# A change to a kernel

A Trainium2 kernel in raw Bass. Each change is traced through the code before it is run; then its result is given, and at the end why.

## The inputs

From the reference program:

~~~python
kernel_name = 'mk_recurrent_d1_jaxref_r8_3ea9d3'
~~~

The reference program's inputs, by name, type and shape:

~~~text
L0_attn_x: float32 [4, 512, 128]
L0_attn_Wq: float32 [8, 128, 128]
L0_attn_Wk: float32 [8, 128, 128]
L0_attn_Wv: float32 [8, 128, 128]
L0_ffn_ln_g: float32 [128]
L0_ffn_ln_b: float32 [128]
L0_ffn_w_qkv: float32 [3072, 128]
L0_ffn_w_lo: float32 [128, 1024]
L0_ffn_rt_q: float32 [2, 128]
L0_ffn_rt_kv: float32 [2, 128]
L0_ffn_qnorm_g: float32 [2, 128]
L0_ffn_cnorm_g: float32 [2, 128]
L0_ffn_null_kv: float32 [2, 2, 16, 1, 64]
L0_ffn_w_q: float32 [2, 1024, 128]
L0_ffn_w_kv: float32 [2, 2048, 128]
L0_ffn_w_out: float32 [2, 128, 1024]
~~~

## The kernel

This version passes the check below. Parts that the changes do not touch are left out, as marked.

~~~python
from contextlib import ExitStack
import numpy as np
import concourse.bass as bass
from concourse import mybir
P = 128
B, N, D = 4, 512, 128
BLK = N // P
NB = B * BLK
HA = 8
DH = 64
H = 16
PAIRS = H // 2
W = 64
NW = N // W
ON_ACT = (3, 4)
WQ = NW - 1
G = 2
NQ, NKV = 32, 128
NITER = 20
CTX = N - W
KV_W0 = 2
KV_SETS = WQ - KV_W0
KV_ROWS = KV_SETS * B * G
Q_ROWS = WQ * B * G
RT_ROWS = 64 + G * B
Q_AT = 64
NEG = -1.0e30
TAKEN = -3.0e38
EPS = [max(4.0 * 0.7**i, 0.03) for i in range(NITER + 1)]
LOWEST = -87.33655
SCALE = DH**-0.5
UNITS = 4
F32 = mybir.dt.float32
BF16 = mybir.dt.bfloat16
ALU = mybir.AluOpType
ACT = mybir.ActivationFunctionType
AX = mybir.AxisListType
def kv_row(w, g, b):
    return (w - KV_W0) * G * B + g * B + b
def q_row(w, g, b):
    return w * G * B + g * B + b
def shape_constants():
# ... lines 43 to 50 left out
    c["cos"] = np.tile(cos.T, (P // (DH // 2), 1))
    c["sin"] = np.tile(sin.T, (P // (DH // 2), 1))
    q, odd = np.arange(P)[:, None] % W, np.arange(P)[:, None] // W == 1
    col = np.arange(BLK * P)[None, :]
    k, i, late = col % W, col // P, col % P // W == 1
# ... lines 56 to 74 left out
    c["eps"] = np.tile(np.stack([1.0 / e, e]).astype(f)[None], (P, 1, 1))
    c["iota"] = np.tile(np.arange(1, CTX + 1, dtype=f), (P, 1))
# ... lines 77 to 85 left out
CONSTS = ["ident", "causal", "cos", "sin", "window", "rmask", "rinvk", "half", "eps", "iota", "base", "own", "fold"]
def build(nc, dram, out):
    ctx = ExitStack()
    with ctx:
        def sb(name, shape, dt=F32):
            return ctx.enter_context(nc.sbuf_tensor(name, shape, dt))
        def sem(name):
            return ctx.enter_context(nc.semaphore(name))
# ... lines 94 to 101 left out
        causal = sb("causal", [P, P])
# ... lines 103 to 124 left out
        NK = sb("NK", [P, G, H])
        NKT = sb("NKT", [H, G, D])
        NV = sb("NV", [H, G, D])
        gscr = sb("gscr", [P, D])
        RS = sb("RS", [P, CTX])
        RU = sb("RU", [P, CTX])
        RE = sb("RE", [P, CTX])
# ... lines 132 to 139 left out
        xrows = nc.dram_tensor("xrows", (B * N, D), F32, kind="Internal").ap()
# ... lines 141 to 144 left out
        EARLY = 14848
        early = sb("early", [P, EARLY])
        STAGE = 13824
        stage = sb("stage", [P, STAGE])
        def part(region, at, shape):
            size = int(np.prod(shape))
            names = "abcdef"[:len(shape)]
            v = region[:, at:at + size]
            if len(shape) == 1:
                return v, at + size
            spec = f"p ({' '.join(names)}) -> p {' '.join(names)}"
            return v.rearrange(spec, **{n: s for n, s in zip(names, shape)}), at + size
# ... lines 157 to 192 left out
        vN, o = part(stage, o, [2, BLK, D])
        simA, o = part(stage, o, [2, 3, N])
        assert o <= before_routed, o
        end_of_a = o
# ... lines 197 to 246 left out
        ps = ctx.enter_context(nc.psum_tensor("ps", [P, 8, N], F32))
# ... lines 248 to 284 left out
        v_in = sem("v_in")
        sc_out = sem("sc_out")
        relu_in = sem("relu_in")
        diag_in = sem("diag_in")
        pv_done = sem("pv_done")
        sT_in = sem("sT_in")
# ... lines 291 to 350 left out
        N_CONST = 2 + 5 + 1
        N_LATE = len(CONSTS) - 1 - 5 + 3
        def at_least(eng, s, n):
            if not isinstance(n, int) or n > 0:
                eng.wait_ge(s, n)
        def sweep(eng, n, body):
            body(0, True, False)
            with eng.Fori(1, n - 1) as i:
                body(i, False, False)
            body(n - 1, False, True)
        def sequences(eng, body):
            body(0, 0, 0, None)
            for g in range(G):
                if g > 0:
                    body(g, 0, g * B, (g - 1, B - 1, g * B - 1))
                with eng.Fori(1, B) as b:
                    body(g, b, b + g * B, (g, b - 1, b + (g * B - 1)))
        LAST = (G - 1, B - 1, G * B - 1)
        A_STEPS = [[(m, m * P, m * P, (m + 1) * P) for m in range(BLK)],
                   [(0, 0, P, N), (2, 3 * P, 3 * P, N)],
                   [(1, 0, 2 * P, N)]]
        block = ctx.enter_context(nc.Block())
        J_GA, J_XNT, J_WV, J_XLNT, J_END = 0, 2, 6, 8, 12
        STEP_HEADS = NITER // UNITS
        NU = B * PAIRS
        NG = NU // 2
        PLACED = 2 * 2 * 16
        W2C_LATE = 8
        W2C_IN_A = 8 - W2C_LATE
        W_NULL, W_W2C = 2 * UNITS, 2 * UNITS + 1
        @block.sync
        def _(sp):
            xv = dram["x"].rearrange("b (k p) d -> p (b k) d", p=P)
            def load_x(b):
                sp.dma_start(x[:, b * BLK:(b + 1) * BLK, :], xv[:, b * BLK:(b + 1) * BLK, :]).then_inc(s_x[b], 16)
            def load_scores(half8):
                heads = slice(HA // 2 * half8, HA // 2 * (half8 + 1))
                sp.dma_start(aq[:, heads, :], dram["Wq"][heads].rearrange("h e d -> e h d")).then_inc(s_wa[half8], 16)
                sp.dma_start(ak[:, heads, :], dram["Wk"][heads].rearrange("h e d -> e h d")).then_inc(s_wa[half8], 16)
# ... lines 390 to 399 left out
            sp.dma_start(lnb[:], dram["ln_b"]).then_inc(s_const, 16)
            early_tiles = {"rmask": rmask, "causal": causal, "rinvk": rinvk, "half": half, "eps": eps}
            for name, t in early_tiles.items():
                sp.dma_start(t[:], dram[name]).then_inc(s_const, 16)
# ... lines 404 to 419 left out
            def place(j, qk, a):
                sp.wait_ge(rot_in, 2 * (2 * j + qk + 1))
                for f in range(2):
                    for h in range(2):
                        at, to = W * a + DH // 2 * h, DH * h + DH // 2 * f
                        sp.dma_start(qkT[to:to + DH // 2, j % 2, qk, a, :],
                                     rot[at:at + DH // 2, qk, f, :]).then_inc(qk_placed[qk][a], 16)
# ... lines 427 to 442 left out
        def _(pool):
# ... lines 444 to 453 left out
            def diagonal(at, column):
                return pool.tensor_copy(flat[:, at:at + (B - 1) * (RT_ROWS + 1) + 1:RT_ROWS + 1],
                                        column.broadcast_to([P, B]))
            for w in range(KV_W0, WQ):
                for g in range(G):
                    diagonal(kv_row(w, g, 0), rtk[:, g:g + 1])
            for g in range(G):
                last = diagonal(Q_AT + g * B, rtq[:, g:g + 1])
            last.then_inc(s_rt, 1)
            pool.wait_ge(prep_in, J_GA + 2)
            def head(h):
                at_least(pool, y_out, 4 * h)
                pool.tensor_copy(gscr[:], GA[:, h, :]).then_inc(g_loaded, 1)
            head(0)
            pool.wait_ge(s_late, 16 * N_LATE)
            for i, t in enumerate((nkb, nvb)):
                for hf in range(2):
                    rows = slice(hf * DH, (hf + 1) * DH)
                    pool.drain()
                    for g in range(G):
                        flat = t[rows, g].rearrange("p a b -> p (a b)")
                        last = pool.tensor_copy(flat[:, hf::H + 2], nkv[rows, i, g, :])
            last.then_inc(s_null, 1)
            pool.drain()
            pool.tensor_copy(windowb[:], windowf[:]).then_inc(s_bf, 1)
# ... lines 479 to 500 left out
            def shifted(u):
                pool.wait_ge(vB_in, u + 1)
                if u >= 2:
                    pool.wait_ge(ax_out, 2 * (u - 1))
                pool.tensor_copy(vS[0:W, u % 2], vB[0:W, u % 2])
                pool.drain()
                pool.tensor_copy(vS[W:P, u % 2, 1:BLK], vB[W:P, u % 2, 0:BLK - 1]).then_inc(vS_in, 1)
                pool.drain()
            def pick_columns(b):
                if b == 0:
                    pool.wait_ge(qcode_in, 1)
                for j in range(BLK):
                    for g in range(G):
                        r = g * B + b
                        t = pool.tensor_scalar(OHQ[:, b * BLK + j, g * W:(g + 1) * W], iota[:, 0:W],
                                               qcode[:, j, r:r + 1], None, ALU.is_equal)
                t.then_inc(ohq_in, 1)
            def gather(g, b, k):
                at = kv_row(k + 1, g, b)
                pool.indirect_dma_start(XF[:, (1 - g) * B + b, k - 1, :], None, xrows,
                                        bass.IndirectOffsetOnAxis(ap=chosen[:, at:at + 1], axis=0)).then_inc(gathered[g * B + b], 16)
# ... lines 522 to 544 left out
            def fetch(g, b, k):
                it = g * B + b
                at_least(pool, cax_out, (it - 1) * WQ + k + 2)
                pool.tensor_copy(XN[:, k, :], xhat[:, b * BLK, :] if k == 0 else
                                 XF[:, (1 - g) * B + b, k - 1, :]).then_inc(xn_in, 1)
            pool.wait_ge(roped, NU)
            for g in range(G):
                for b in range(B):
                    it = g * B + b
                    pool.wait_ge(gathered[it], 16 * KV_SETS)
                    for k in range(KV_SETS + 1):
                        fetch(g, b, k)
                        if 1 <= it <= B and k > 0:
                            gather(1, it - 1, k)
                    if it == 0:
# ... lines 560 to 567 left out
        def _(pe):
            def bank(i, n=1):
                return ps[:, i] if n == 1 else ps[:, i:i + n]
            def job(k):
                at_least(pe, prep_in, k - 3)
                return bank(4 + k % 4)
            def product(to, j, lhs, rhs):
                for k in range(4):
                    h = 8 * (j // 2) + 2 * k + j % 2
                    rows = slice(DH * (h % 2), DH * (h % 2 + 1))
                    t = pe.matmul(to[:, k * D:(k + 1) * D], lhs[rows, h // 2, :], rhs[rows, h // 2, :],
                                  start=True, stop=True)
                return t
# ... lines 581 to 615 left out
            def clear_sums(b):
                pe.matmul(bank(b), identb[:], zerob[:], start=True, stop=False)
            clear_sums(0)
            def a_y(h, b, jobs=0):
                u = 4 * h + b
                pe.wait_ge(g_loaded, h + 1)
                at_least(pe, v_in, u)
                if jobs:
                    pe.wait_ge(w_in, min(jobs, W_W2C + W2C_IN_A))
                pe.matmul(bank(7), gscr[:], xnT[:, b, :], start=True, stop=True).then_inc(y_out, 1)
            def a_v(h, b):
                u = 4 * h + b
                pe.wait_ge(y_in, u + 1)
                for k in range(BLK):
                    t = pe.matmul(ps[:, 7, k * D:(k + 1) * D], xnT[:, b, k * P:(k + 1) * P],
                                  wvT[:, bass.ds(h, 1), :].rearrange("p o d -> p (o d)"), start=True, stop=True)
                t.then_inc(v_out, 1)
            def a_scores(h, b, s):
                u = 4 * h + b
                if s == 0:
                    pe.wait_ge(y_in, u + 1)
                if s == 0:
                    at_least(pe, diag_in, u)
                else:
                    at_least(pe, relu_in, 2 * u + s - 2)
                for m, at, q0, q1 in A_STEPS[s]:
                    t = pe.matmul(ps[:, 4 + s, at:at + q1 - q0], xnT[:, b, m * P:(m + 1) * P],
                                  yT[:, b % 2, q0:q1], start=True, stop=True)
                t.then_inc(sc_out, 1)
            def a_sums(h, b, s):
                u = 4 * h + b
                if s == 0:
                    pe.wait_ge(v_in, u + 1)
                    pe.wait_ge(diag_in, u + 1)
                else:
                    pe.wait_ge(relu_in, 2 * u + s)
                for m, at, q0, q1 in A_STEPS[s]:
                    t = pe.matmul(ps[:, b, q0:q1], vN[:, b % 2, m, :], simA[:, b % 2, s, at:at + q1 - q0],
                                  start=False, stop=False, skip_group_check=True)
                return t
            def weights(job, prior):
                pe.wait_ge(v_in, prior)
                at_least(pe, w_in, job)
                if job == W_NULL:
                    pe.wait_ge(s_wc, 32)
                    pe.wait_ge(s_wo, 32)
                    pe.wait_ge(s_null, 1)
                    for p in range(PAIRS):
                        for i, (null, w) in enumerate(((nkb, cq), (nkb, cq), (nvb, co), (nvb, co))):
                            g = i % G
                            t = pe.matmul(ps[NQ * i:NQ * i + H, 7, 0:P], null[:, g, p, :], w[:, g * PAIRS + p, :],
                                          start=(p == 0), stop=(p == PAIRS - 1))
                            if p == PAIRS - 1 and i < 3:
                                t.then_inc(nulls_out, 1)
                else:
                    t = product(bank(7), job - W_W2C, cv, co)
                t.then_inc(w_out, 1)
            def score_weights(job, prior):
                pe.wait_ge(v_in, prior)
                at_least(pe, w_in, job)
                if job == 0:
                    pe.wait_ge(s_wc, 32)
# ... lines 678 to 685 left out
            def close(b):
                pe.matmul(bank(b), identb[:], zerob[:], start=False, stop=True).then_inc(pv_done, 1)
            def b_project(s):
                j, qk = divmod(s, 2)
                b, p = divmod(2 * j, PAIRS)
                if s > 0:
                    pe.wait_ge(roped, s)
                for f in range(2):
                    t = pe.matmul(bank(f), wqk[:, qk, f, p // 2, :], xlnT[:, b, :], start=True, stop=True)
                t.then_inc(qk_out, 1)
            a_y(0, 0)
            a_v(0, 0)
            def head(h, first, last):
                for b in range(UNITS):
                    nh, nb = (h, b + 1) if b < UNITS - 1 else (h + 1, 0)
                    more = not (last and b == UNITS - 1)
                    at = W_W2C + 2 * b
                    jobs = (at, at + 1) if last and 2 * b < W2C_IN_A else ()
                    ready = (0, 4, 6, 8)[b] if first else 0
                    a_scores(h, b, 0)
                    if b > 0:
                        a_sums(h, b - 1, 2)
                    elif not first:
                        a_sums(h - 1, UNITS - 1, 2)
                    if last and b > 0:
                        close(b - 1)
                    if not more:
                        pe.wait_ge(s_wq, 1)
                        pe.wait_ge(sT_in, 2)
                        b_project(0)
                    if more:
                        a_y(nh, nb, ready if first else at if last and b > 0 else W_NULL + 1)
                    a_scores(h, b, 1)
                    if more and (jobs or first):
                        a_v(nh, nb)
                    if first and b == 1:
                        pe.wait_ge(logits_in, 1)
                    if first and b > 0:
                        clear_sums(b)
                    a_sums(h, b, 0)
                    if first:
                        if b == 0:
                            score_weights(0, prior=4 * h + b + 2)
                    elif jobs and more:
                        weights(jobs[0], prior=4 * h + b + 2)
                    elif more:
                        a_v(nh, nb)
                    a_scores(h, b, 2)
                    a_sums(h, b, 1)
                    if jobs and more:
                        weights(jobs[1], prior=4 * h + b + 2)
                    if first and b < UNITS - 1:
                        score_weights(2 * b + 2, prior=4 * h + b + 2)
                    if first and b == UNITS - 1:
                        weights(W_NULL, prior=4 * h + b + 2)
            sweep(pe, HA, head)
            b_project(1)
            a_sums(HA - 1, UNITS - 1, 2)
            close(UNITS - 1)
            def code_columns():
                pe.wait_ge(codes, 2)
                pe.wait_ge(w_in, W_NULL + 1)
                pe.transpose(ps[:, 4, 0:KV_ROWS], RE[0:KV_ROWS, 0:NKV], ident[0:KV_ROWS, 0:KV_ROWS])
                rows = slice(Q_AT, Q_AT + Q_ROWS)
                for g in range(G):
                    pe.transpose(ps[:, 5, W + g * H:W + (g + 1) * H], NKT[:, g, :], ident[0:H, 0:H])
                pe.transpose(ps[:, 5, 0:Q_ROWS], qhalf[rows, :], ident[rows, rows]).then_inc(code_out, 1)
            def b_values(u):
                b, p = divmod(u, PAIRS)
                if u == 0:
                    pe.wait_ge(sT_in, UNITS - 1)
                if u >= 2:
                    pe.wait_ge(pT_in, 2 * (u - 1))
                for k in range(BLK):
                    t = pe.matmul(ps[:, 2, k * P:(k + 1) * P], xlnT[:, b, k * P:(k + 1) * P],
                                  wv[:, p, :], start=True, stop=True)
                t.then_inc(vB_out, 1)
# ... lines 763 to 787 left out
            def b_turn_probs(u):
                pe.wait_ge(vB_in, min(u + 2, NU))
                if u > 0:
                    pe.wait_ge(pT_in, 2 * u)
                for h in range(2):
                    pe.wait_ge(norm_in, 2 * u + h + 1)
                    for i in range(BLK):
                        t = pe.transpose(ps[:, 2 + h, i * P:(i + 1) * P], pB[:, u % 2, BLK * h + i, :], ident[:])
                    t.then_inc(pT_out, 1)
# ... lines 797 to 810 left out
            def b_out(u):
                b, p = divmod(u, PAIRS)
                if p == 0 and b > 0:
                    pe.wait_ge(loc_in, b)
                pe.wait_ge(ax_in, u + 1)
                for k in range(BLK):
                    to = slice(k * P, (k + 1) * P)
                    t = pe.matmul(ps[:, 7, to], axB[:, u % 2, to], bo[:, p, :], start=(p == 0 and k == 0),
                                  stop=(p == PAIRS - 1), skip_group_check=True)
                t.then_inc(out_done, 1)
            def pick_queries(b):
                pe.wait_ge(ohq_in, b + 1)
                if b < 2:
                    pe.wait_ge(roped, NU)
                else:
                    pe.wait_ge(qsel_in, b - 1)
                for j in range(BLK):
                    t = pe.matmul(ps[:, b % 2, j * P:(j + 1) * P], xhat[:, b * BLK + j, :],
                                  OHQ[:, b * BLK + j, :], start=True, stop=True)
                t.then_inc(qsel_out, 1)
            def late_weights(n):
                for j in (n, n + 1):
                    pe.wait_ge(w_in, W_W2C + max(j - 1, W2C_IN_A))
                    product(bank(6 + j % 2), j, cv, co).then_inc(w_out, 1)
# ... lines 835 to 867 left out
            def turn(it, k):
                at_least(pe, xt_in, it * 6 + k)
                at_least(pe, xn_in, it * 6 + k + 1)
                pe.transpose(ps[:, 4, 0:P], XN[:, k, :], ident[:]).then_inc(xt_out, 1)
            def expand(g, b, it, s):
                if s > 1:
                    at_least(pe, (u_act, u_dve)[s % 2], it * 4 + s // 2)
                elif s == 0:
                    at_least(pe, cout_in, it - 1)
                for i in range(2):
                    t = pe.matmul(ps[:, s % 2, i * WQ * NQ:(i + 1) * WQ * NQ], G2[:, g * H + 2 * s + i, :],
                                  qsel[:, g, bass.ds(b, 1), NQ:].rearrange("p o n -> p (o n)"),
                                  start=True, stop=True)
                t.then_inc(u_out, 1)
            def nulls():
                for g in range(G):
                    for b in range(B):
                        for hf in range(2):
                            n = min(P, (WQ - 4 * hf) * NQ)
                            at = (g * B * 2 + b * 2 + hf) * H
                            t = pe.matmul(ps[0:n, 5, at:at + H], qsel[:, g, b, NQ + hf * P:NQ + hf * P + n], NK[:, g, :],
                                          start=True, stop=True)
                t.then_inc(null_out, 1)
            def scores(it, w):
                k, n = max(w - 1, 0), (W if w == 0 else P)
                pe.wait_ge(xt_in, it * 6 + k + 1)
                if w == 0:
                    pe.wait_ge(null_in, 1)
                    pe.wait_ge(u_act, it * 4 + 4)
                    pe.wait_ge(u_dve, it * 4 + 4)
                    at_least(pe, cexp_in, it * WQ)
                elif w >= 3:
                    pe.wait_ge(cexp_in, it * WQ + w - 2)
# ... lines 901 to 905 left out
            def turn_probs(it, w):
                pe.wait_ge(cnorm_in, it * WQ + w + 1)
                at_least(pe, cpT_in, it * WQ + w)
                for hg in range(4):
                    t = pe.transpose(ps[:, 3, hg * P:(hg + 1) * P], pC[:, w % 3, hg, :], ident[:])
                t.then_inc(cpT_out, 1)
            def mix(it, w):
                n = W if w == 0 else P
                pe.wait_ge(cpT_in, it * WQ + w + 1)
                at_least(pe, cax_in, it * WQ + w)
                pe.matmul(ps[:, 2, :], XN[0:n, max(w - 1, 0), :], pTC[0:n, w % 2, :],
                          start=True, stop=True).then_inc(cax_out, 1)
            def null_probs(it):
                pe.wait_ge(pn16_in, it + 1)
                for w in range(WQ):
                    t = pe.matmul(ps[0:H, 1, 256 + w * NQ:256 + (w + 1) * NQ],
                                  pn16[:, 4 * w:4 * w + 4, :].rearrange("p a b -> p (a b)"), fold[:],
                                  start=True, stop=True)
                t.then_inc(pnT_out, 1)
            def project(g, it, part):
                if part == 0:
                    pe.wait_ge(cax_in, it * WQ + WQ)
                for h in range(part * H // 2, (part + 1) * H // 2):
                    pe.matmul(ps[:, 0, 0:WQ * NQ], W2C[:, g * H + h, :],
                              axC[:, h].rearrange("p w q -> p (w q)"), start=(h == 0), stop=False)
                if part == 1:
                    pe.wait_ge(pnT_in, it + 1)
                    pe.matmul(ps[:, 0, 0:WQ * NQ], NV[:, g, :], pnT[:], start=False, stop=True).then_inc(cout_out, 1)
            def sequence(g, b, it, before):
                if before:
                    pg, _, pit = before
                if not before:
                    b_turn_probs(end)
                    pe.wait_ge(qsel_in, B)
# ... lines 940 to 984 left out
            sequences(pe, sequence)
            def turn_back(b, early=True, late=True):
                at_least(pe, ft_in, 3 * b)
                if early:
                    for j in range(BLK):
# ... lines 990 to 995 left out
                    t.then_inc(ft_out, 1)
                if late:
                    for j in range(BLK):
                        to = slice(j * P, (j + 1) * P)
                        t = pe.transpose(ps[:, 6, to], oT[:, b, j].rearrange("p g s -> p (g s)"), ident[:])
                    t.then_inc(ft_out, 1)
            def spread(b):
                pe.wait_ge(ft_in, 3 * b + 3)
                at_least(pe, y_ready, b)
                for j in range(BLK):
                    t = pe.matmul(ps[:, 5, j * P:(j + 1) * P], OHS[:, b % 2, j, :], oN[:, b % 2, j, :], start=True, stop=True)
                t.then_inc(fin_out, 1)
            def last_turn(b):
                pe.wait_ge(ft_in, 3 * b + 2)
                for hf in range(2):
                    for j in range(2):
                        t = pe.transpose(ps[:, (6, 4)[hf], j * P:(j + 1) * P],
                                         oT[:, b, 2 * hf + j].rearrange("p g s -> p (g s)"), ident[:])
                    t.then_inc(ft_out, 1)
            def last_spread(b):
                pe.wait_ge(y_ready, b)
                for hf in range(2):
                    pe.wait_ge((ft_in, oN_half)[hf], (3 * b + 3, 1)[hf])
                    for j in range(2):
                        t = pe.matmul(ps[:, (5, 3)[hf], j * P:(j + 1) * P], OHS[:, b % 2, 2 * hf + j, :],
                                      oN[:, b % 2, 2 * hf + j, :], start=True, stop=True)
                    t.then_inc(fin_out, 1)
# ... lines 1023 to 1036 left out
            spread(2)
            turn_back(3, late=False)
            project(g, it, 1)
            pe.wait_ge(cout_in, G * B)
# ... lines 1041 to 1043 left out
        def _(act):
# ... lines 1045 to 1049 left out
            def job(k):
                act.wait_ge(prep_out, k + 1)
                return ps[:, 4 + k % 4, :]
            def evacuate(j0, n, to):
                for j in range(n):
                    act.activation(to[:, 4 * j:4 * j + 4, :], job(j0 + j).rearrange("p (a b) -> p a b", b=D),
                                   ACT.Copy).then_inc(prep_in, 1)
            def by_half(to, j):
                at = 8 * (j // 2) + j % 2
                return to[:, at:at + 7:2, :]
# ... lines 1060 to 1071 left out
            act.activation(cgs[:], cg[:], ACT.Copy, scale=SCALE)
            def descend(i, first=False):
                if first:
                    act.wait_ge(r_start, 1)
                else:
                    act.wait_ge(r_u, i)
                act.activation(RE[:], rmask[:] if first else RU[:], ACT.Exp, scale=eps[:, 0, bass.ds(i, 1)],
                               accum_out=rsum[:])
                act.drain()
                act.activation(rln[:], rsum[:], ACT.Ln, scale=rinvk[:, 0:1]).then_inc(r_l, 1)
            def a_y(h, b):
                act.wait_ge(y_out, 4 * h + b + 1)
                act.activation(yT[:, b % 2, :], ps[:, 7, :], ACT.Copy).then_inc(y_in, 1)
            def a_relu(h, b, s):
                act.wait_ge(sc_out, 3 * (4 * h + b) + s + 1)
                n = (N, 2 * P)[s - 1]
                act.activation(simA[:, b % 2, s, 0:n], ps[:, 4 + s, 0:n], ACT.Relu,
                               scale=1.0 / N).then_inc(relu_in, 1)
            def weights(job, at=7):
                act.wait_ge(w_out, job + 1)
                blocks = ps[:, at, :].rearrange("p (a b) -> p a b", b=D)
                if job == W_NULL:
                    act.wait_ge(nulls_out, 3)
                    for i in range(2 * G):
                        t = act.activation((NKT, NV)[i // G][:, i % G, :], ps[NQ * i:NQ * i + H, 7, 0:P], ACT.Copy)
                else:
                    to, gain, j = (G2, qg, job) if job < W_NULL else (W2C, cg, job - W_W2C)
                    g = j * G // 8
                    t = act.activation(by_half(to, j), blocks, ACT.Copy, scale=gain[:, g:g + 1])
                t.then_inc(w_in, 1)
            a_y(0, 0)
            act.wait_ge(s_late, 16 * N_LATE)
            def head(h, first=False, last=False, steps=False, jobs=None):
                for b in range(UNITS):
                    if not (last and b == UNITS - 1):
                        a_y(*((h, b + 1) if b < UNITS - 1 else (h + 1, 0)))
                    busy = jobs is not None and not (last and 2 * b >= W2C_IN_A)
                    a_relu(h, b, 1)
                    if first and b == 0:
                        weights(0)
                        weights(1, 3)
                    elif busy and not first:
                        weights(jobs + 2 * b)
                    a_relu(h, b, 2)
                    if steps:
                        descend(4 * h + b, first=(first and b == 0))
                    if first and b < UNITS - 1:
                        weights(2 * b + 2)
                        weights(2 * b + 3, 3)
                    elif busy and not first:
                        weights(jobs + 2 * b + 1)
                if jobs == 0:
                    weights(W_NULL)
            head(0, first=True, steps=True, jobs=0)
            with act.Fori(1, STEP_HEADS) as h:
                head(h, steps=True)
            with act.Fori(STEP_HEADS, HA - 1) as h:
                head(h)
            head(HA - 1, last=True, jobs=W_W2C)
            def b_exp(u, h):
                act.wait_ge(max_in, 2 * u + h + 1)
                if h == 0 and u >= 2:
                    act.wait_ge(pT_out, 2 * (u - 1))
                for i in range(BLK):
                    at = BLK * h + i
                    t = act.activation(pB[:, u % 2, at, :], ps[:, 4 + h, i * P:(i + 1) * P], ACT.Exp,
                                       bias=nmB[:, u % 2, at:at + 1], accum_out=rsB[:, u % 2, at:at + 1])
                t.then_inc(exp_in, 1)
            def b_probs(u):
                for h in range(2):
                    act.wait_ge(pT_out, 2 * u + h + 1)
                    act.activation(pTB[:, BLK * h:BLK * (h + 1)], ps[:, 2 + h].rearrange("p (i n) -> p i n", n=P),
                                   ACT.Copy).then_inc(pT_in, 1)
            def b_mixed(u):
                act.wait_ge(ax_out, 2 * (u + 1))
                if u >= 2:
                    act.wait_ge(out_done, u - 1)
                act.activation(axB[:, u % 2, :], ps[:, 6, :], ACT.Copy).then_inc(ax_in, 1)
            def b_valued(u):
                act.wait_ge(vB_out, u + 1)
                act.activation(vB[:, u % 2], ps[:, 2, :].rearrange("p (k d) -> p k d", d=P), ACT.Copy).then_inc(vB_in, 1)
            def b_local(b):
                act.wait_ge(out_done, PAIRS * (b + 1))
                if b == 0:
                    act.wait_ge(rcnt_in, 1)
                for k in range(BLK):
                    to = slice(k * P, (k + 1) * P)
                    t = act.activation(loc[:, b, to], ps[:, 7, to], ACT.Copy, scale=rcnt[:, k, b:b + 1])
                t.then_inc(loc_in, 1)
# ... lines 1161 to 1164 left out
            for u in range(NU):
# ... lines 1166 to 1171 left out
                if u + 1 < NU:
                    b_valued(u + 1)
                if u > 1 and u % PAIRS == 1:
                    b_local(u // PAIRS - 1)
            end = NU - 1
            def turned(it, k):
                act.wait_ge(xt_out, it * 6 + k + 1)
                act.activation(XT[:, k % 2, :], ps[:, 4, 0:P], ACT.Copy).then_inc(xt_in, 1)
            def expanded(g, it, s):
                act.wait_ge(u_out, it * 8 + s + 1)
                act.activation(U[:, :, 2 * s:2 * s + 2, :].rearrange("p w h q -> p h w q"),
                               ps[:, 0, 0:2 * WQ * NQ].rearrange("p (h w q) -> p h w q", h=2, q=NQ),
                               ACT.Copy, scale=cgs[:, g:g + 1]).then_inc(u_act, 1)
            def probs(it, w):
                n, k = (W if w == 0 else P), w % 3
                act.wait_ge(cmax_in, it * WQ + w + 1)
                for hg in range(4):
                    act.activation(pC[:, k, hg, 0:n], ps[:, 5 + k, hg * P:hg * P + n], ACT.Exp,
                                   bias=nmC[:, k, hg:hg + 1], accum_out=rsC[:, k, hg:hg + 1])
                act.activation(pnC[:, 4 * w:4 * w + 4], dnC[:, k, :], ACT.Exp).then_inc(cexp_in, 1)
            def probs_turned(it, w):
                n = W if w == 0 else P
                act.wait_ge(cpT_out, it * WQ + w + 1)
                at_least(act, cax_out, it * WQ + w - 1)
                act.activation(pTC[0:n, w % 2, :], ps[0:n, 3, :], ACT.Copy).then_inc(cpT_in, 1)
            def mixed(it, w):
                act.wait_ge(cax_out, it * WQ + w + 1)
                act.activation(axC[:, :, w, :], ps[:, 2, :].rearrange("p (h q) -> p h q", q=NQ),
                               ACT.Copy).then_inc(cax_in, 1)
            def projected(g, b, it):
                act.wait_ge(cout_out, it + 1)
                act.activation(oT[:, bass.ds(b, 1), 0, g, NQ:].rearrange("p o s -> p (o s)"), ps[:, 0, 0:NQ], ACT.Copy)
                act.activation(oT[:, bass.ds(b, 1), 1:, g, :].rearrange("p o j s -> p (o j) s"),
                               ps[:, 0, NQ:WQ * NQ].rearrange("p (j s) -> p j s", s=W),
                               ACT.Copy).then_inc(cout_in, 1)
            def sequence(g, b, it, before):
                if before:
                    mixed(before[2], 3)
                if not before:
                    b_probs(end)
                expanded(g, it, 0)
# ... lines 1213 to 1244 left out
            def turned_back(b, parts=(0, 1, 2)):
                for i in parts:
                    t, k = ((OHS, 4), (sN, 7), (oN, 6))[i]
                    act.wait_ge(ft_out, 3 * b + i + 1)
                    if i == 0:
                        at_least(act, fin_out, b - 1)
                    if i == 1:
                        at_least(act, res_in, b - 1)
                    act.activation(t[:, b % 2], ps[:, k, :].rearrange("p (j n) -> p j n", j=BLK),
                                   ACT.Copy).then_inc(ft_in, 1)
            def exps(b):
                act.wait_ge(y_ready, b + 1)
                at_least(act, res_in, b - 1)
                act.activation(eN[:, b % 2], yN[:, b % 2], ACT.Tanh).then_inc(e_ready, 1)
            def last_exps(b):
                act.wait_ge(res_in, b - 1)
                for hf in range(2):
                    half2 = slice(2 * hf, 2 * hf + 2)
                    act.wait_ge(y_ready, b + 1 + hf)
                    act.activation(eN[:, b % 2, half2], yN[:, b % 2, half2], ACT.Tanh).then_inc(e_ready, 1)
# ... lines 1265 to 1282 left out
        def _(dve):
            def rsqrt_step(n0, n1):
                r, v, t = rs3[:, n0:n1], var3[:, n0:n1], tmp3[:, n0:n1]
                dve.tensor_tensor(t, r, r, ALU.mult)
                dve.drain()
                dve.tensor_tensor(t, t, v, ALU.mult)
                dve.drain()
                dve.tensor_scalar(t, t, -0.5, 1.5, ALU.mult, ALU.add)
                dve.drain()
                dve.tensor_tensor(r, r, t, ALU.mult)
                dve.drain()
# ... lines 1294 to 1331 left out
            def new_bound(i):
                dve.wait_ge(r_l, i + 1)
                dve.tensor_scalar(rna[:], rln[:], eps[:, 1, bass.ds(i, 1)], rm[:, 0:1], ALU.mult, ALU.add)
                dve.drain()
            def descend(i):
                new_bound(i - 1)
                dve.tensor_tensor(rm[:], rsmax[:], rna[:], ALU.min)
                dve.drain()
                dve.tensor_scalar(RU[:], RS[:], rna[:, 0:1], rm[:, 0:1], ALU.min, ALU.subtract).then_inc(r_u, 1)
            def pick(rows, n):
                dve.max(rm8[rows, :], RU[rows, 0:n])
                dve.drain()
                dve.match_replace(RU[rows, 0:n], rm8[rows, :], RU[rows, 0:n], TAKEN)
                dve.drain()
            def a_v(h, b):
                dve.wait_ge(v_out, 4 * h + b + 1)
                dve.tensor_copy(vN[:, b % 2], ps[:, 7, :].rearrange("p (k d) -> p k d", d=D)).then_inc(v_in, 1)
            def a_diag(h, b):
                dve.wait_ge(sc_out, 3 * (4 * h + b) + 1)
                blocks = lambda t: t.rearrange("p (m n) -> p m n", n=P)
                dve.scalar_tensor_tensor(out=blocks(simA[:, b % 2, 0, :]), in0=blocks(ps[:, 4, :]), scalar=0.0,
                                         in1=causal[:].unsqueeze(1).broadcast_to([P, BLK, P]),
                                         op0=ALU.max, op1=ALU.mult).then_inc(diag_in, 1)
            a_v(0, 0)
            dve.wait_ge(s_late, 16 * N_LATE)
            for to in range(2):
                dve.tensor_copy(windowx[W * to:W * (to + 1), :],
                                windowf[W * (1 - to):W * (2 - to), :]).then_inc(s_swapped, 1)
            def exponents():
                new_bound(NITER - 1)
                dve.tensor_scalar(RU[:], RS[:], rna[:, 0:1], 0.0, ALU.subtract, ALU.min)
                dve.drain()
                dve.tensor_scalar(RU[:], RU[:], 1.0 / EPS[NITER], LOWEST, ALU.mult, ALU.max)
                dve.drain()
            def number():
                dve.scalar_tensor_tensor(out=RS[kvrows, :], in0=RU[kvrows, :], scalar=TAKEN / 2, in1=iota[kvrows, :],
                                         op0=ALU.is_lt, op1=ALU.mult)
# ... lines 1369 to 1381 left out
            def position(i):
                eight = slice(8 * i, 8 * i + 8)
                dve.max(RE[kvrows, eight], RS[kvrows, :])
                dve.drain()
                dve.match_replace(RS[kvrows, :], RE[kvrows, eight], RS[kvrows, :], 0.0)
                dve.drain()
            def choose(slot):
                if slot < NKV // 8:
                    pick(kvrows, CTX)
                elif slot == NKV // 8:
                    number()
                elif 0 <= slot - FIRST_POSITION < NKV // 8:
                    position(slot - FIRST_POSITION)
                elif slot == FIRST_POSITION + NKV // 8:
                    dve.tensor_scalar(RE[kvrows, 0:NKV], RE[kvrows, 0:NKV], base[kvrows, 0:1], None,
                                      ALU.add).then_inc(codes, 1)
            def sums(b):
                dve.wait_ge(pv_done, b + 1)
                dve.tensor_tensor(sT[:, b, :], ps[:, b, :], xnT[:, b, :], ALU.add).then_inc(sT_in, 1)
            kvrows = slice(0, KV_ROWS)
            FIRST_POSITION = 3 * (NKV // 8 // 3 + 1)
            def head(h, first=False, steps=False, late=None, last=False):
                for b in range(UNITS):
                    a_diag(h, b)
                    if late is not None:
                        choose(3 * (late * UNITS + b))
                        choose(3 * (late * UNITS + b) + 1)
                    if not (last and b == UNITS - 1):
                        a_v(*((h, b + 1) if b < UNITS - 1 else (h + 1, 0)))
                    if first:
                        for k in range(b * BLK, (b + 1) * BLK):
                            t = dve.tensor_scalar(xhat[:, k, :], xn[:, k, :], rs3[:, 2, k:k + 1], 2.0**20,
                                                  ALU.mult, ALU.mult)
                        t.then_inc(s_xhat, 1)
                        if b == 0:
                            dve.wait_ge(s_spread, 16 * WQ)
                            dve.tensor_reduce(rsmax[:], RS[:], AX.X, ALU.max)
                            dve.drain().then_inc(r_start, 1)
                    if steps and not (first and b == 0):
                        descend(4 * h + b)
                    if late is not None:
                        choose(3 * (late * UNITS + b) + 2)
                        if late == 0:
                            pick(qrows, W)
                    if last and b > 0:
                        sums(b - 1)
            head(0, first=True, steps=True)
            with dve.Fori(1, STEP_HEADS) as h:
                head(h, steps=True)
            exponents()
            head(STEP_HEADS, late=0)
            head(STEP_HEADS + 1, late=1)
            assert STEP_HEADS + 2 == HA - 1 and NQ // 8 == UNITS
            head(HA - 1, late=2, last=True)
            def b_rope(s):
                k = s % 2
                dve.wait_ge(qk_out, s + 1)
                if s >= 2:
                    dve.wait_ge(rot_in, 2 * (s - 1))
                for to, table in ((rc, cos), (rs, sin)):
                    t = dve.tensor_tensor(to[:, k], ps[:, 0:2], table[:].unsqueeze(1).broadcast_to([P, 2, N]), ALU.mult)
                t.then_inc(roped, 1)
            dve.wait_ge(w_in, W_NULL + 1)
            b_rope(0)
            b_rope(1)
# ... lines 1447 to 1466 left out
            def b_max(u):
                for h in range(2):
                    dve.wait_ge(sim_out[h], 2 * (u + 1))
                    dve.tensor_reduce(nmB[:, u % 2, BLK * h:BLK * (h + 1)], ps[:, 4 + h].rearrange("p (i n) -> p i n", n=P),
                                      AX.X, ALU.max, negate=True).then_inc(max_in, 1)
            def b_norm(u, h):
                at = slice(BLK * h, BLK * (h + 1))
                dve.wait_ge(exp_in, 2 * u + h + 1)
                dve.reciprocal(riB[:, at], rsB[:, u % 2, at])
                dve.drain()
                dve.tensor_tensor(pB[:, u % 2, at], pB[:, u % 2, at],
                                  riB[:, at].unsqueeze(2).broadcast_to([P, BLK, P]), ALU.mult).then_inc(norm_in, 1)
            dve.wait_ge(pv_done, B)
            def picked(b):
                if b == 0:
                    dve.wait_ge(qk_placed[1][1], PLACED * NG)
                dve.wait_ge(qsel_out, b + 1)
                dve.tensor_copy(qsel[:, :, b, :].rearrange("p g (j s) -> p g j s", s=W),
                                ps[:, b % 2, :].rearrange("p (j g s) -> p g j s", g=G, s=W)).then_inc(qsel_in, 1)
# ... lines 1486 to 1497 left out
            def expanded(g, it, s):
                dve.wait_ge(u_out, it * 8 + s + 1)
                dve.tensor_scalar(U[:, :, 2 * s:2 * s + 2, :].rearrange("p w h q -> p h w q"),
                                  ps[:, 1, 0:2 * WQ * NQ].rearrange("p (h w q) -> p h w q", h=2, q=NQ),
                                  cgs[:, g:g + 1], None, ALU.mult).then_inc(u_dve, 1)
            def null_logits():
                dve.wait_ge(null_out, 1)
                for wi in range(4):
                    for h4 in range(4):
                        pick = 1 if wi < WQ - 4 else 2
                        got = ps[NQ * wi:NQ * (wi + 1), 5, 0:2 * P].rearrange("p (m a b) -> p m a b", a=4, b=4)
                        to = nsC[NQ * h4:NQ * (h4 + 1)].rearrange("p g b (f w) a -> p (g b f) w a", f=2)
                        t = dve.tensor_scalar(to[:, 0:2 * G * B:pick, wi, :], got[:, 0:2 * G * B:pick, :, h4], -SCALE,
                                              None, ALU.mult)
                t.then_inc(null_in, 1)
                dve.drain()
            def maxima(g, b, it, w):
                n, k = (W if w == 0 else P), w % 3
                dve.wait_ge(csim_out, it * WQ + w + 1)
                nm = nmC[:, k, :]
                null = nsC[:, g, bass.ds(b, 1), w, :].rearrange("p o a -> p (o a)")
                dve.tensor_reduce(nm, ps[:, 5 + k, :].rearrange("p (h n) -> p h n", n=P)[:, :, 0:n], AX.X,
                                  ALU.max, negate=True)
                dve.drain()
                dve.tensor_tensor(nm, nm, null, ALU.min)
                dve.drain()
                dve.tensor_tensor(dnC[:, k, :], nm, null, ALU.subtract).then_inc(cmax_in, 1)
            def norms(it, w):
                n, k = (W if w == 0 else P), w % 3
                dve.wait_ge(cexp_in, it * WQ + w + 1)
                at = slice(4 * w, 4 * w + 4)
                dve.tensor_tensor(riC[:, at], rsC[:, k, :], pnC[:, at], ALU.add)
                dve.drain()
                dve.reciprocal(riC[:, at], riC[:, at])
                dve.drain()
                dve.tensor_tensor(pC[:, k, :, 0:n], pC[:, k, :, 0:n],
                                  riC[:, at].unsqueeze(2).broadcast_to([P, 4, n]), ALU.mult).then_inc(cnorm_in, 1)
            def probs_turned(it, w):
                n = W if w == 0 else P
                dve.wait_ge(cpT_out, it * WQ + w + 1)
                at_least(dve, cax_out, it * WQ + w - 1)
                dve.tensor_copy(pTC[0:n, w % 2, :], ps[0:n, 3, :]).then_inc(cpT_in, 1)
            def spread_null(it):
                dve.drain()
                dve.tensor_tensor(pnall[:], pnC[:], riC[:], ALU.mult)
                dve.drain()
                at_least(dve, pnT_out, it)
                dve.tensor_tensor(pn16[:], pnall[:].unsqueeze(2).broadcast_to([P, WQ * 4, 4]),
                                  own[:, 0:4].unsqueeze(1).broadcast_to([P, WQ * 4, 4]),
                                  ALU.mult).then_inc(pn16_in, 1)
            def null_turned(it):
                dve.wait_ge(pnT_out, it + 1)
                dve.tensor_copy(pnT[:], ps[0:H, 1, 256:256 + WQ * NQ]).then_inc(pnT_in, 1)
            def sequence(g, b, it, before):
                if not before:
                    null_logits()
                expanded(g, it, 1)
# ... lines 1555 to 1572 left out
                for w in range(WQ - 3):
                    maxima(g, b, it, w + 3)
                    norms(it, w + 2)
                    if w + 1 not in ON_ACT:
                        probs_turned(it, w + 1)
            sequences(dve, sequence)
# ... lines 1579 to 1583 left out
            def gate_input(b, halves=(None,)):
                for hf in halves:
                    at = slice(0, BLK) if hf is None else slice(2 * hf, 2 * hf + 2)
                    n = at.stop - at.start
                    dve.wait_ge(fin_out, b + 1 + (hf or 0))
                    got = ps[:, 3 if hf == 1 else 5, 0:n * P].rearrange("p (j n) -> p j n", j=n)
                    dve.tensor_tensor(yN[:, b % 2, at], got, loc[:, b, :].rearrange("p (j n) -> p j n", j=BLK)[:, at],
                                      ALU.add).then_inc(y_ready, 1)
            def product(b):
                dve.wait_ge(ft_in, 3 * b + 2)
                dve.drain()
                dve.tensor_tensor(sN[:, b % 2], sN[:, b % 2], yN[:, b % 2], ALU.mult)
                dve.drain()
            def result(b, hf=None):
                at = slice(0, BLK) if hf is None else slice(2 * hf, 2 * hf + 2)
                dve.wait_ge(e_ready, b + 1 + (hf or 0))
                dve.scalar_tensor_tensor(out=eN[:, b % 2, at], in0=eN[:, b % 2, at], scalar=1.0, in1=sN[:, b % 2, at],
                                         op0=ALU.add, op1=ALU.mult)
                dve.drain()
                dve.tensor_tensor(res[:, b * BLK + at.start:b * BLK + at.stop, :], eN[:, b % 2, at],
                                  x[:, b * BLK + at.start:b * BLK + at.stop, :], ALU.add).then_inc(res_in, 1)
# ... lines 1605 to 1618 left out
def kernel(L0_attn_x, L0_attn_Wq, L0_attn_Wk, L0_attn_Wv, L0_ffn_ln_g, L0_ffn_ln_b, L0_ffn_w_qkv, L0_ffn_w_lo,
# ... lines 1620 to 1644 left out
    dram = {k[3:]: nc.dram_tensor(k, v.shape, mybir.dt.from_np(v.dtype), kind="ExternalInput").ap()
            for k, v in arrays.items()}
    out = nc.dram_tensor("out", (B, N, D), F32, kind="ExternalOutput").ap()
# ... lines 1648 to 1651 left out
~~~

## The check

Each version is built for the chip and then run in the instruction-level simulator with its race detector on. The run must end, and the outputs must be finite and agree with the reference within bounds. A version can fail by a data race, a semaphore race, a deadlock, NaN or inf, wrong values, a read of memory that it has not written, or a refusal by the build. The simulator fills memory that was never written with NaN and refuses most reads of bytes that still belong to an earlier tile.

## Change 1, to the kernel above

~~~diff
--- before.py
+++ after.py
@@ -366,9 +366,11 @@
                 with eng.Fori(1, B) as b:
                     body(g, b, b + g * B, (g, b - 1, b + (g * B - 1)))
         LAST = (G - 1, B - 1, G * B - 1)
-        A_STEPS = [[(m, m * P, m * P, (m + 1) * P) for m in range(BLK)],
-                   [(0, 0, P, N), (2, 3 * P, 3 * P, N)],
-                   [(1, 0, 2 * P, N)]]
+        A_STEPS = [[(0, 0, 0, N)],
+                   [(1, 0, P, N), (3, 3 * P, 3 * P, N)],
+                   [(2, 0, 2 * P, N)]]
+        A_DIAG = [(0, 1), (0, 2), (0, 1)]
+        A_REST = [(P, N), (P, 3 * P), (P, 2 * P)]
         block = ctx.enter_context(nc.Block())
         J_GA, J_XNT, J_WV, J_XLNT, J_END = 0, 2, 6, 8, 12
         STEP_HEADS = NITER // UNITS
@@ -634,10 +636,8 @@
                 u = 4 * h + b
                 if s == 0:
                     pe.wait_ge(y_in, u + 1)
-                if s == 0:
-                    at_least(pe, diag_in, u)
-                else:
-                    at_least(pe, relu_in, 2 * u + s - 2)
+                at_least(pe, diag_in, 3 * u + s - 2)
+                at_least(pe, relu_in, 3 * u + s - 2)
                 for m, at, q0, q1 in A_STEPS[s]:
                     t = pe.matmul(ps[:, 4 + s, at:at + q1 - q0], xnT[:, b, m * P:(m + 1) * P],
                                   yT[:, b % 2, q0:q1], start=True, stop=True)
@@ -646,9 +646,8 @@
                 u = 4 * h + b
                 if s == 0:
                     pe.wait_ge(v_in, u + 1)
-                    pe.wait_ge(diag_in, u + 1)
-                else:
-                    pe.wait_ge(relu_in, 2 * u + s)
+                pe.wait_ge(diag_in, 3 * u + s + 1)
+                pe.wait_ge(relu_in, 3 * u + s + 1)
                 for m, at, q0, q1 in A_STEPS[s]:
                     t = pe.matmul(ps[:, b, q0:q1], vN[:, b % 2, m, :], simA[:, b % 2, s, at:at + q1 - q0],
                                   start=False, stop=False, skip_group_check=True)
@@ -1084,8 +1083,8 @@
                 act.activation(yT[:, b % 2, :], ps[:, 7, :], ACT.Copy).then_inc(y_in, 1)
             def a_relu(h, b, s):
                 act.wait_ge(sc_out, 3 * (4 * h + b) + s + 1)
-                n = (N, 2 * P)[s - 1]
-                act.activation(simA[:, b % 2, s, 0:n], ps[:, 4 + s, 0:n], ACT.Relu,
+                q0, q1 = A_REST[s]
+                act.activation(simA[:, b % 2, s, q0:q1], ps[:, 4 + s, q0:q1], ACT.Relu,
                                scale=1.0 / N).then_inc(relu_in, 1)
             def weights(job, at=7):
                 act.wait_ge(w_out, job + 1)
@@ -1103,6 +1102,7 @@
             act.wait_ge(s_late, 16 * N_LATE)
             def head(h, first=False, last=False, steps=False, jobs=None):
                 for b in range(UNITS):
+                    a_relu(h, b, 0)
                     if not (last and b == UNITS - 1):
                         a_y(*((h, b + 1) if b < UNITS - 1 else (h + 1, 0)))
                     busy = jobs is not None and not (last and 2 * b >= W2C_IN_A)
@@ -1346,11 +1346,12 @@
             def a_v(h, b):
                 dve.wait_ge(v_out, 4 * h + b + 1)
                 dve.tensor_copy(vN[:, b % 2], ps[:, 7, :].rearrange("p (k d) -> p k d", d=D)).then_inc(v_in, 1)
-            def a_diag(h, b):
-                dve.wait_ge(sc_out, 3 * (4 * h + b) + 1)
-                blocks = lambda t: t.rearrange("p (m n) -> p m n", n=P)
-                dve.scalar_tensor_tensor(out=blocks(simA[:, b % 2, 0, :]), in0=blocks(ps[:, 4, :]), scalar=0.0,
-                                         in1=causal[:].unsqueeze(1).broadcast_to([P, BLK, P]),
+            def a_diag(h, b, s):
+                dve.wait_ge(sc_out, 3 * (4 * h + b) + s + 1)
+                first, n = A_DIAG[s]
+                blocks = lambda t: t.rearrange("p (m n) -> p m n", n=P)[:, first:first + 3 * n - 2:3, :]
+                dve.scalar_tensor_tensor(out=blocks(simA[:, b % 2, s, :]), in0=blocks(ps[:, 4 + s, :]), scalar=0.0,
+                                         in1=causal[:].unsqueeze(1).broadcast_to([P, n, P]),
                                          op0=ALU.max, op1=ALU.mult).then_inc(diag_in, 1)
             a_v(0, 0)
             dve.wait_ge(s_late, 16 * N_LATE)
@@ -1402,12 +1403,18 @@
             FIRST_POSITION = 3 * (NKV // 8 // 3 + 1)
             def head(h, first=False, steps=False, late=None, last=False):
                 for b in range(UNITS):
-                    a_diag(h, b)
+                    a_diag(h, b, 0)
                     if late is not None:
                         choose(3 * (late * UNITS + b))
+                    if not first:
+                        a_diag(h, b, 1)
+                    if late is not None:
                         choose(3 * (late * UNITS + b) + 1)
                     if not (last and b == UNITS - 1):
                         a_v(*((h, b + 1) if b < UNITS - 1 else (h + 1, 0)))
+                    if first:
+                        a_diag(h, b, 1)
+                    a_diag(h, b, 2)
                     if first:
                         for k in range(b * BLK, (b + 1) * BLK):
                             t = dve.tensor_scalar(xhat[:, k, :], xn[:, k, :], rs3[:, 2, k:k + 1], 2.0**20,
~~~

### Trace

1. The hunks in order.
- `A_STEPS` is regrouped by key block. Step 0 holds m=0, step 1 holds m=1 and m=3, step 2 holds m=2. `A_DIAG` and `A_REST` are new (PSUM banks 4, 5, 6).
- `a_scores`: each step now waits on both `diag_in` and `relu_in` at `3 * u + s - 2`.
- `a_sums`: each step waits on both at `3 * u + s + 1`.
- `a_relu`: takes s = 0, 1, 2 and reads columns `q0:q1` of bank 4+s into the same columns of `simA`.
- Scalar `head`: adds `a_relu(h, b, 0)` before `a_y`.
- `a_diag`: gains s, strided blocks, and bank 4+s.
- Vector `head`: three `a_diag` calls, placed around `choose` and `a_v`.

2. Do the shapes cover what `a_sums` reads?
- Step 0 puts queries 0:512 at columns 0:512. `A_DIAG[0]` selects blocks `0:1:3`, which is block 0, and the rest is 128:512.
- Step 1 puts queries 128:512 at 0:384 and 384:512 at 384:512. Blocks `0:4:3` are 0 and 3, and the rest is 128:384.
- Step 2 puts queries 256:512 at 0:256. Block 0 is diagonal and the rest is 128:256.
- All ten causal block pairs occur once. The columns read are exactly the columns written, by `a_diag` or by `a_relu` under `simA[:, b % 2, s, ...]`. No unwritten column is read.
- The `causal` broadcast is `[P, n, P]` with n = 1, 2, 1, matching input and output. There is one PSUM tensor input, which is legal for the Vector engine.

3. Do the counts match? Each unit now raises `diag_in` by 3 and `relu_in` by 3.
- For u=0 the score thresholds are -2, -1, 0, so `at_least` skips them.
- For u=1 they are 1, 2, 3, which are the same bank's reads of unit 0.
- For u=31 they are 91, 92, 93.
- The sums thresholds are 3u+1, 3u+2, 3u+3, and the last is 96, equal to 32 × 3.
- Each semaphore has one raising engine, and that engine raises in step order. Scores therefore never overwrite an unread bank, and sums never read early.

4. Could `simA` be overwritten while unit u-2 is being summed? Before `a_scores(u, 0)`, the TensorE queue has already issued `a_sums(u-2, 2)`, in the loop body of unit u-1. The Trainium skill's TensorE page says that matmuls complete in program order. A raised `sc_out` therefore implies that those sums are done. Both writers wait on `sc_out`, so the double buffer holds.

5. Does the new order block?
- In a middle unit, TensorE runs scores 0, the previous sums 2, y, scores 1, sums 0, v, scores 2, sums 1.
- The Scalar engine runs relu 0, then y, relu 1 and relu 2.
- The Vector engine runs diag 0, diag 1, v, diag 2.
- Sums 0 needs relu 0 and diag 0, both available after scores 0. The v product needs `y_in`, which follows relu 0. Diag 2 waits for scores 2, issued after v, and the Vector `a_v` stands before diag 2. Nothing here waits on its own successor.

6. The first head. TensorE issues `a_v(nh, nb)` directly after scores 1. The Vector engine takes diag 0, then `a_v`, then diag 1 and diag 2, so `prior=2` for `score_weights(0)` is met before scores 2 is needed. The Scalar engine has relu 0, `a_y` and relu 1 before `weights(0)`. Diag 2 now stands before the increment of `r_start`, and scores 2 does not need `r_start`. `score_weights` is partly left out. Its printed waits on `v_in`, `w_in` and `s_wc` form no cycle.

7. The last head. `W2C_IN_A` is 0, so `jobs` is empty. At b=3, `b_project(0)` needs `sT_in` 2, which came from `sums(0)` and `sums(1)` at b=1 and b=2. `sums(2)` follows all three diagonals of b=3. `close(2)` precedes the rest of unit 31's scores, so no cycle appears. The later write of bank 4 in `code_columns` follows sums waits on `relu_in` 94 and `diag_in` 94, so it trails both readers.

8. Neighbours on the Vector engine. The diagonal between two `choose` calls touches `ps`, `causal` and `simA`, while `pick` and `position` touch `RU`, `rm8`, `RE` and `RS` and end in `dve.drain()`. Moving a diagonal there removes no drain. `number` is partly left out and unchanged.

9. Who reads each PSUM bank now, and does anything order the two readers? Take u=0, s=0.
- The Vector engine runs `dve.wait_ge(sc_out, 3 * (4 * h + b) + s + 1)`, which is `sc_out >= 1`, and reads bank 4 columns 0:128.
- The Scalar engine runs `act.wait_ge(sc_out, 3 * (4 * h + b) + s + 1)`, also `sc_out >= 1`, and reads bank 4 columns 128:512.
- Neither waits on `diag_in` or `relu_in`; only TensorE does.
- The two reads cover all four quadrants of one bank and start from the same increment.

10. Do disjoint columns make this safe? There is no byte overlap, so there is no ordinary read-write race. The Trainium skill's PSUM page, however, states that two engines on one bank × quadrant collide, reads against reads included, and that disjoint columns do not help. It reports `PSUM_COLLISION` and wrong data in the readers. Bank 4 of the earlier code was read only by `a_diag`, and banks 5 and 6 only by `a_relu`. The regrouping removes that separation.

11. Is it confined to step 0? For s=1 at u=5 both engines wait for `sc_out >= 17`. The Vector engine reads blocks 0 and 3 of bank 5 and the Scalar engine reads 128:384. For s=2 both wait for `sc_out >= 18` on bank 6. Preceding work may separate some pairs in time, but no semaphore does so in any unit. The suspicion stands for all three banks.

12. Weighing. Index coverage, counts, double buffering and liveness close in steps 2 to 8. The remaining fault is the unordered Scalar and Vector access to one PSUM bank, met first at bank 4 in unit 0. The doubt is whether the detector counts a pair of reads as a conflict, as the chip does. If it does not, the values are right and the version would pass. The likeliest outcome is a report of a PSUM bank conflict.

Verdict before the run: it fails with a data race (chance of passing: 45 in 100).

### Result

The version failed with a data race.

~~~text
PsumBankConflict: PSUM bank conflict (core 0): Activation READ(ps) and the earlier DVE READ(ps) both use PSUM bank 4, partitions 0-31, and nothing orders them: the earlier instruction is DVE instruction #86 and engine Activation is only synchronized with DVE instructions through #77.
Prior Instruction I-6606 : DVE TensorScalarPtr wait:S[sc_out]>=1 out=[dt.float32@stage_set+2048:[[13824, 128], [1, 128]]] in=[dt.float32@ps_set+2048:[[4096, 128], [1, 128]], 0, dt.float32@causal_set:[[128, 128], [1, 128]]] op0=AluOpType.max reverse0=False op1=AluOpType.mult reverse1=False apply_transpose=False is_tensor_scalar_addr=False is_scalar_tensor_tensor=True is_tensor_tensor_scan=False negate_second_output=False  update:S[diag_in]++1
Current Instruction I-4984 : ACT Activation wait:S[sc_out]>=1 out=[dt.float32@stage_set+2176:[[13824, 128], [1, 384]]] in=[dt.float32@ps_set+2176:[[4096, 128], [1, 384]], 0, 0.001953125, 0] func=ActivationFunctionType.Relu  update:S[relu_in]++1
~~~

## Trying a fix

Steps 9 to 11 found this fault: Activation I-4984 and DVE I-6606 both read PSUM bank 4, ordered only after `sc_out>=1`. A repair that keeps both readers in banks 4, 5 and 6 must order them; the shared `a_relu` can wait for the matching `diag_in` count.

~~~diff
--- before.py
+++ after.py
@@ -1084,4 +1084,5 @@
             def a_relu(h, b, s):
                 act.wait_ge(sc_out, 3 * (4 * h + b) + s + 1)
+                act.wait_ge(diag_in, 3 * (4 * h + b) + s + 1)
                 q0, q1 = A_REST[s]
                 act.activation(simA[:, b % 2, s, q0:q1], ps[:, 4 + s, q0:q1], ACT.Relu,
~~~

The count `3 * (4 * h + b) + s + 1` is what `a_diag` of the same unit and step raises, so the Scalar read follows the Vector read in all three banks. The new risk is a cycle: in the first head diagonal 1 follows `a_v`, which needs `a_y`, but `a_y` precedes relu 1. Diagonal 2 precedes the `s_spread` wait. No printed wait closes a cycle; left-out lines keep some doubt. Chance of passing: 88 in 100.

The patched version passed the check.

The run confirms that ordering the two readers clears the report; the patched version was not run on a chip. The patch cures the fault and keeps the regrouping. It gives up the overlap of the two reads of one bank, and it also holds the Scalar work that stands behind the wait, such as `a_y` after relu 0, until that diagonal is done. With it, the `sc_out` wait in `a_relu` is implied by `diag_in`. A wait in `a_diag` on `relu_in` instead is another place.

## Why change 1 failed

The deciding rule is in the message: two engines use one PSUM bank and quadrant, reads included, and nothing orders them; the Trainium skill's PSUM page says that on the chip such reads collide when they overlap in time, disjoint columns included. That page measured error 1004 and wrong data in overlapping reads, so a chip is at risk too.

Before the change both functions also waited on `sc_out`, but for different steps of a unit, and the bank split protected them.

The trace in hindsight. Steps 9 and 10 decided it: a shared producer wait and column separation do not order the readers.

Step 10 is false in "Bank 4 of the earlier code was read only by `a_diag`, and banks 5 and 6 only by `a_relu`". `b_max` and `b_exp` also read banks 4 and 5, `turned` reads bank 4, and `b_mixed` reads bank 6. The split holds only between `a_diag` and `a_relu`.

The counts in steps 3, 7 and 11 recount correctly. Step 6 leaned on the partly omitted `score_weights`.

The result settles step 12's doubt: the detector does count a pair of reads. The conflicts on banks 5 and 6 in step 11 were never reported on their own; the patched version orders them with the same wait.

To carry over. When a change lets two of TensorE, ScalarE and VectorE access the same PSUM bank and quadrant, reads included, check that a wait, direct or through another engine, puts one access after the other's completion; disjoint columns and a shared wait on the TensorE producer do not order two reads.
